# A change to a kernel

A Trainium2 kernel in Tile. Each change is traced through the code before it is run; then its result is given, and at the end why.

## The inputs

The reference program's inputs, by name, type and shape:

~~~text
x: float32 [128, 64, 768]
adj: float32 [128, 64, 64]
L0_gnn_W_left: float32 [768, 768]
L0_gnn_b_left: float32 [768]
L0_gnn_W_self: float32 [768, 768]
L0_gnn_b_self: float32 [768]
L0_gnn_W_right: float32 [768, 768]
L0_gnn_b_right: float32 [768]
L0_gnn_gamma: float32 [768]
L0_gnn_beta: float32 [768]
L1_gnn_Wq: float32 [768, 768]
L1_gnn_bq: float32 [768]
L1_gnn_Wk: float32 [768, 768]
L1_gnn_bk: float32 [768]
L1_gnn_Wv: float32 [768, 768]
L1_gnn_bv: float32 [768]
L1_gnn_beta: float32 []
~~~

## The kernel

This version passes the check below.

~~~python
import math
from contextlib import ExitStack
import concourse.bass as bass
import concourse.tile as tile
from concourse import mybir
from concourse.masks import make_identity
from concourse._compat import with_exitstack
F32 = mybir.dt.float32
AF = mybir.ActivationFunctionType
ALU = mybir.AluOpType
AX = mybir.AxisListType
PSUM = bass.MemoryType.PSUM
P = 128
B, L, D = 128, 64, 768
H, HD = 12, 64
KC = D // P
HALF = D // 2
T = 2
NTOK = T * P
NBLK = B * L // NTOK
NHG = 3
GF = D // NHG
MASKED = -9000000000000000.0
@with_exitstack
def gnn_two_layers(ctx: ExitStack, tc, x, adj, wl, bl, ws, bs, wr, br, gamma, beta,
                   wq, bq, wk, bk, wv, bv, abeta, out):
    nc = tc.nc
    const = ctx.enter_context(tc.tile_pool(name="const", bufs=1))
    xp = ctx.enter_context(tc.tile_pool(name="xp", bufs=2))
    p2 = ctx.enter_context(tc.tile_pool(name="p2", bufs=2))
    p1 = ctx.enter_context(tc.tile_pool(name="p1", bufs=1))
    st = ctx.enter_context(tc.tile_pool(name="st", bufs=3))
    ps_proj = ctx.enter_context(tc.tile_pool(name="ps_proj", bufs=2, space=PSUM))
    ps_tr = ctx.enter_context(tc.tile_pool(name="ps_tr", bufs=2, space=PSUM))
    ps_mm = ctx.enter_context(tc.tile_pool(name="ps_mm", bufs=2, space=PSUM))
    ps_sc = ctx.enter_context(tc.tile_pool(name="ps_sc", bufs=1, space=PSUM))
    x_t = x.rearrange("b l d -> (b l) d").rearrange("(n t p) d -> n p t d", t=T, p=P)
    adj_t = adj.rearrange("b l m -> (b l) m").rearrange("(n t p) m -> n p t m", t=T, p=P)
    out_t = out.rearrange("b l d -> (b l) d").rearrange("(n t p) d -> n p t d", t=T, p=P)
    blocks = {}
    def load(n):
        xt = xp.tile([P, T, D], F32, tag="x", name=f"x_{n}")
        at = xp.tile([P, T, L], F32, tag="adj", name=f"adj_{n}")
        nc.sync.dma_start(out=xt, in_=x_t[n])
        nc.sync.dma_start(out=at, in_=adj_t[n])
        blocks[n] = {"x": xt, "adj": at}
    load(0)
    def weight(w, name):
        t = const.tile([P, KC, D], F32, tag=name, name=name)
        nc.sync.dma_start(out=t, in_=w.rearrange("(c p) e -> p c e", p=P))
        return t
    def row(v, name):
        t = const.tile([P, D], F32, tag=name, name=name)
        nc.scalar.dma_start(out=t, in_=v.partition_broadcast(P))
        return t
    def column(v, name):
        t = const.tile([P, KC], F32, tag=name, name=name)
        nc.scalar.dma_start(out=t, in_=v.rearrange("(c p) -> p c", p=P))
        return t
    w_l0 = [weight(wl, "wl"), weight(wr, "wr"), weight(ws, "ws")]
    b_l0 = [row(bl, "bl"), row(br, "br"), row(bs, "bs")]
    gamma_b = row(gamma, "gamma")
    beta_b = row(beta, "beta")
    wq_s, wk_s, wv_s = weight(wq, "wq"), weight(wk, "wk"), weight(wv, "wv")
    bq_c, bk_c = column(bq, "bq"), column(bk, "bk")
    bv_b = row(bv, "bv")
    abeta_c = const.tile([P, 1], F32, tag="abeta", name="abeta")
    nc.scalar.dma_start(out=abeta_c, in_=abeta.partition_broadcast(P))
    ident = const.tile([P, P], F32, tag="ident", name="ident")
    make_identity(nc, ident)
    ident_g = const.tile([P, L], F32, tag="ident_g", name="ident_g")
    nc.vector.tensor_add(ident_g, ident[:, 0:L], ident[:, L:P])
    own = const.tile([P, 2, L], F32, tag="own", name="own")
    nc.vector.memset(own, 0.0)
    nc.vector.memset(own[0:L, 0, :], 1.0)
    nc.vector.memset(own[L:P, 1, :], 1.0)
    tri = const.tile([P, 2, P], F32, tag="tri", name="tri")
    nc.gpsimd.memset(tri, 1.0)
    for s, sign in enumerate((1, -1)):
        nc.gpsimd.affine_select(
            out=tri[:, s, :], in_=tri[:, s, :], compare_op=ALU.is_gt, fill=0.0,
            base=0, pattern=[[-sign, P]], channel_multiplier=sign,
        )
    e_bd = []
    for i in range(2):
        t = const.tile([P, T * 4, P], F32, tag=f"ebd{i}", name=f"ebd{i}")
        nc.gpsimd.memset(t, 0.0)
        e_bd.append(t)
    def transposed(src, xT, t):
        for c0 in range(0, KC, 3):
            ps = ps_tr.tile([P, 4, P], F32, tag="tr", name="ps_x")
            for c in range(3):
                nc.tensor.transpose(ps[:, c, :], src[:, t, (c0 + c) * P : (c0 + c + 1) * P], ident)
            nc.scalar.copy(xT[:, c0 : c0 + 3, t * P : (t + 1) * P], ps[:, 0:3, :])
    def moments(v, eps):
        stats = st.tile([P, 2, 6], F32, tag="stats", name="stats")
        for h in range(2):
            nc.vector.bn_stats(stats[:, h, :], v[:, h * HALF : (h + 1) * HALF])
        mv = st.tile([P, 2], F32, tag="mv", name="mv")
        nc.vector.bn_aggr(mv, stats.rearrange("p h s -> p (h s)"))
        std = st.tile([P, 1], F32, tag="std", name="std")
        nc.vector.tensor_scalar_add(std, mv[:, 1:2], eps)
        nc.scalar.activation(std, std, AF.Sqrt)
        rstd = st.tile([P, 1], F32, tag="rstd", name="rstd")
        nc.vector.reciprocal(rstd, std)
        return mv[:, 0:1], rstd
    def attention0(n):
        blk = blocks[n]
        xt, at = blk["x"], blk["adj"]
        xT = p2.tile([P, KC, NTOK], F32, tag="xT", name=f"hT_{n}")
        blk["hT"] = xT
        for t in range(T):
            transposed(xt, xT, t)
        u = ps_mm.tile([P, T, L], F32, tag="mm", name=f"u_{n}")
        for t in range(T):
            for g in range(2):
                tok = slice(t * P + g * L, t * P + (g + 1) * L)
                for c in range(KC):
                    nc.tensor.matmul(u[g * L : (g + 1) * L, t, :], lhsT=xT[:, c, tok], rhs=xT[:, c, tok],
                                     start=(c == 0), stop=(c == KC - 1))
        def bc(v):
            return v[:, :, None].to_broadcast([P, T, L])
        mx = st.tile([P, T], F32, tag="mx0", name="mx0")
        nc.vector.tensor_reduce(mx, u, AX.X, ALU.max)
        a = p2.tile([P, T, L], F32, tag="a", name=f"a_{n}")
        nc.vector.tensor_tensor(a, u, bc(mx), ALU.subtract)
        nc.scalar.activation(a, a, AF.Exp, scale=1.0 / math.sqrt(D))
        z = st.tile([P, T], F32, tag="z0", name="z0")
        nc.vector.tensor_reduce(z, a, AX.X, ALU.add)
        rz = st.tile([P, T], F32, tag="rz0", name="rz0")
        nc.vector.reciprocal(rz, z)
        nc.vector.tensor_tensor(a, a, bc(rz), ALU.mult)
        nc.vector.tensor_tensor(a, a, at, ALU.mult)
        d = st.tile([P, T], F32, tag="d0", name="d0")
        nc.vector.tensor_reduce(d, a, AX.X, ALU.add)
        nc.vector.tensor_scalar_add(d, d, 1e-10)
        rd = st.tile([P, T], F32, tag="rd0", name="rd0")
        nc.vector.reciprocal(rd, d)
        nc.vector.tensor_tensor(a, a, bc(rd), ALU.mult)
        tmp = p1.tile([P, T, L], F32, tag="dg_t", name="dg_t")
        nc.vector.tensor_tensor(tmp, a, ident_g[:, None, :].to_broadcast([P, T, L]), ALU.mult)
        dg = st.tile([P, T], F32, tag="dg", name=f"dg_{n}")
        nc.vector.tensor_reduce(dg, tmp, AX.X, ALU.add)
        abd = p1.tile([P, T, 2, L], F32, tag="abd", name="abd")
        for t in range(T):
            nc.vector.tensor_tensor(abd[:, t], a[:, t : t + 1, :].to_broadcast([P, 2, L]), own, ALU.mult)
        aps = ps_tr.tile([P, 4, P], F32, tag="tr", name="ps_a")
        for t in range(T):
            nc.tensor.transpose(aps[:, t, :], abd[:, t].rearrange("p g m -> p (g m)"), ident)
        aT = p1.tile([P, T, 2, P], F32, tag="aT", name=f"aT_{n}")
        for s in range(2):
            nc.vector.tensor_tensor(aT[:, :, s, :], aps[:, 0:T, :],
                                    tri[:, s : s + 1, :].to_broadcast([P, T, P]), ALU.mult)
        blk["aT"], blk["dg"] = aT, dg
        m8 = p2.tile([P, T, L], F32, tag="m8", name=f"m8_{n}")
        nc.vector.tensor_scalar(m8, at, 0.0, 1.0 / math.sqrt(HD), ALU.is_gt, ALU.mult)
        add = p2.tile([P, T, L], F32, tag="add", name=f"add_{n}")
        off = p1.tile([P, T, L], F32, tag="off", name="off")
        nc.vector.tensor_scalar(off, at, 0.0, MASKED, ALU.is_le, ALU.mult)
        nc.vector.tensor_scalar(add, at, 0.0, abeta_c, ALU.max, ALU.mult)
        nc.vector.tensor_add(add, add, off)
        blk["m8"], blk["add"] = m8, add
    def layer0(n, t):
        blk = blocks[n]
        xt, hT, aT, dg = blk["x"], blk["hT"], blk["aT"], blk["dg"]
        o = p1.tile([P, D], F32, tag="o", name=f"o_{n}_{t}")
        for h in range(2):
            cols = slice(h * HALF, (h + 1) * HALF)
            hid = []
            for w, b, nm in zip(w_l0, b_l0, ("hl", "hr", "hs")):
                ps = ps_proj.tile([P, 512], F32, tag="proj", name=f"ps_{nm}")
                for c in range(KC):
                    nc.tensor.matmul(ps[:, 0:HALF], lhsT=hT[:, c, t * P : (t + 1) * P], rhs=w[:, c, cols],
                                     start=(c == 0), stop=(c == KC - 1))
                hv = p2.tile([P, HALF], F32, tag=nm, name=nm)
                nc.vector.tensor_tensor(hv, ps[:, 0:HALF], b[:, cols], ALU.add)
                hid.append(hv)
            ps = ps_mm.tile([P, 512], F32, tag="mm", name="ps_ctx")
            for s in range(2):
                nc.tensor.matmul(ps[:, 0:HALF], lhsT=aT[:, t, s, :], rhs=hid[s], start=(s == 0), stop=(s == 1))
            nc.vector.scalar_tensor_tensor(o[:, cols], hid[2], dg[:, t : t + 1], ps[:, 0:HALF], ALU.mult, ALU.add)
        mean, rstd = moments(o, 1e-12)
        nc.vector.scalar_tensor_tensor(o, o, mean, gamma_b, ALU.subtract, ALU.mult)
        nc.vector.scalar_tensor_tensor(o, o, rstd, beta_b, ALU.mult, ALU.add)
        nc.vector.scalar_tensor_tensor(o, o, 0.0, xt[:, t, :], ALU.max, ALU.add)
        mean, rstd = moments(o, 1e-5)
        nc.vector.tensor_scalar(xt[:, t, :], o, mean, rstd, ALU.subtract, ALU.mult)
    def values(n):
        blk = blocks[n]
        xT = p2.tile([P, KC, NTOK], F32, tag="xT", name=f"xT_{n}")
        v = p1.tile([P, T, D], F32, tag="v", name=f"v_{n}")
        blk["xT"], blk["v"] = xT, v
        for t in range(T):
            transposed(blk["x"], xT, t)
            for h in range(2):
                cols = slice(h * HALF, (h + 1) * HALF)
                ps = ps_proj.tile([P, 512], F32, tag="proj", name="ps_v")
                for c in range(KC):
                    nc.tensor.matmul(ps[:, 0:HALF], lhsT=xT[:, c, t * P : (t + 1) * P], rhs=wv_s[:, c, cols],
                                     start=(c == 0), stop=(c == KC - 1))
                nc.vector.tensor_tensor(v[:, t, cols], ps[:, 0:HALF], bv_b[:, cols], ALU.add)
    def scores(n, hg):
        blk = blocks[n]
        qk = []
        for w, b, nm in ((wq_s, bq_c, "q"), (wk_s, bk_c, "k")):
            ps = ps_proj.tile([P, 2, NTOK], F32, tag="proj", name=f"ps_{nm}")
            r = p1.tile([P, 2, NTOK], F32, tag=nm, name=nm)
            for c in range(2):
                e = 2 * hg + c
                for k in range(KC):
                    nc.tensor.matmul(ps[:, c, :], lhsT=w[:, k, e * P : (e + 1) * P], rhs=blk["xT"][:, k, :],
                                     start=(k == 0), stop=(k == KC - 1))
            for c in range(2):
                e = 2 * hg + c
                nc.scalar.activation(r[:, c, :], ps[:, c, :], AF.Identity, bias=b[:, e : e + 1])
            qk.append(r)
        q, k = qk
        s = p1.tile([P, T, 2, 2, L], F32, tag="s", name="s")
        sc = [ps_sc.tile([P, T, 2, L], F32, tag=f"sc{r}", name=f"sc{r}") for r in range(2)]
        for t in range(T):
            for c in range(2):
                for r in range(2):
                    rows = slice(r * HD, (r + 1) * HD)
                    for g in range(2):
                        tok = slice(t * P + g * L, t * P + (g + 1) * L)
                        nc.tensor.matmul(sc[r][g * L : (g + 1) * L, t, c, :], lhsT=q[rows, c, tok],
                                         rhs=k[rows, c, tok], start=True, stop=True)
        m8, add = blk["m8"], blk["add"]
        for r in range(2):
            nc.vector.tensor_tensor(s[:, :, :, r, :], sc[r], m8[:, :, None, :].to_broadcast([P, T, 2, L]), ALU.mult)
        s4 = s.rearrange("p t c r m -> p t (c r) m")
        s8 = s.rearrange("p t c r m -> p (t c r) m")
        nc.vector.tensor_tensor(s4, s4, add[:, :, None, :].to_broadcast([P, T, 4, L]), ALU.add)
        mx = st.tile([P, T * 4], F32, tag="mx1", name="mx1")
        nc.vector.tensor_reduce(mx, s8, AX.X, ALU.max)
        nc.vector.tensor_tensor(s8, s8, mx[:, :, None].to_broadcast([P, T * 4, L]), ALU.subtract)
        e = e_bd[(n * NHG + hg) % 2]
        for g in range(2):
            rows = slice(g * L, (g + 1) * L)
            nc.scalar.activation(e[rows, :, rows], s8[rows], AF.Exp)
        z = st.tile([P, T * 4], F32, tag="z1", name="z1")
        nc.vector.tensor_reduce(z, e, AX.X, ALU.add)
        rz = st.tile([P, T * 4], F32, tag="rz1", name="rz1")
        nc.vector.reciprocal(rz, z)
        return n, hg, e, rz
    def attend(n, hg, e, rz):
        blk = blocks[n]
        xt, v = blk["x"], blk["v"]
        eT = p2.tile([P, T * 4, P], F32, tag="eT", name="eT")
        for t in range(T):
            ps = ps_tr.tile([P, 4, P], F32, tag="tr", name="ps_e")
            for j in range(4):
                nc.tensor.transpose(ps[:, j, :], e[:, 4 * t + j, :], ident)
            nc.scalar.copy(eT[:, 4 * t : 4 * t + 4, :], ps)
        y = ps_mm.tile([P, T * 4, HD], F32, tag="mm", name="ps_y")
        for t in range(T):
            for j in range(4):
                f = (4 * hg + j) * HD
                nc.tensor.matmul(y[:, 4 * t + j, :], lhsT=eT[:, 4 * t + j, :], rhs=v[:, t, f : f + HD],
                                 start=True, stop=True)
        ys = p2.tile([P, T, GF], F32, tag="ys", name="ys")
        nc.vector.tensor_tensor(ys.rearrange("p t (j d) -> p (t j) d", d=HD), y,
                                rz[:, :, None].to_broadcast([P, T * 4, HD]), ALU.mult)
        res = xt[:, :, hg * GF : (hg + 1) * GF]
        nc.vector.tensor_add(res, res, ys)
    def finish(n):
        xt = blocks[n]["x"]
        for t in range(T):
            mean, rstd = moments(xt[:, t, :], 1e-5)
            nc.vector.tensor_scalar(xt[:, t, :], xt[:, t, :], mean, rstd, ALU.subtract, ALU.mult)
        nc.sync.dma_start(out=out_t[n], in_=xt)
        del blocks[n]
    attention0(0)
    pending = None
    for n in range(NBLK):
        if n + 1 < NBLK:
            load(n + 1)
        layer0(n, 0)
        if pending is not None:
            attend(*pending)
            finish(n - 1)
            pending = None
        layer0(n, 1)
        if n + 1 < NBLK:
            attention0(n + 1)
        values(n)
        for hg in range(NHG):
            part = scores(n, hg)
            if pending is not None:
                attend(*pending)
            pending = part
    attend(*pending)
    finish(NBLK - 1)
_INS = ["x", "adj", "L0_gnn_W_left", "L0_gnn_b_left", "L0_gnn_W_self", "L0_gnn_b_self", "L0_gnn_W_right",
        "L0_gnn_b_right", "L0_gnn_gamma", "L0_gnn_beta", "L1_gnn_Wq", "L1_gnn_bq", "L1_gnn_Wk", "L1_gnn_bk",
        "L1_gnn_Wv", "L1_gnn_bv", "L1_gnn_beta"]
_TRANSPOSED = ("L0_gnn_W_left", "L0_gnn_W_self", "L0_gnn_W_right")
def kernel(**inputs):
    import numpy as _np
    import concourse.bacc as _bacc
    import concourse.tile as _tile
    from concourse import mybir as _mybir
    from concourse.bass_utils import run_bass_kernel_spmd as _run
    nc = _bacc.Bacc("TRN2", target_bir_lowering=False, num_devices=1)
    arrays, args = {}, []
    for name in _INS:
        a = _np.asarray(inputs[name])
        if name in _TRANSPOSED:
            a = a.T
        a = _np.ascontiguousarray(a).reshape(a.shape or (1,))
        arrays[f"in_{name}_dram"] = a
        args.append(nc.dram_tensor(f"in_{name}_dram", a.shape, _mybir.dt.from_np(a.dtype), kind="ExternalInput").ap())
    out = nc.dram_tensor("out_0_dram", (B, L, D), F32, kind="ExternalOutput").ap()
    with _tile.TileContext(nc) as tc:
        gnn_two_layers(tc, *args, out)
    r = _run(nc, [arrays], core_ids=[0])
    return r.results[0]["out_0_dram"]
~~~

## The check

Each version is built for the chip and then run in the instruction-level simulator with its race detector on. The run must end, and the outputs must be finite and agree with the reference within bounds. A version can fail by a data race, a semaphore race, a deadlock, NaN or inf, wrong values, a read of memory that it has not written, or a refusal by the build. The simulator fills memory that was never written with NaN and refuses most reads of bytes that still belong to an earlier tile. Tile gives a tile its slot at its first write; tiles of one tag take their slots in the order in which the code first writes them, while other ready work may be reordered; a deadlock over slots is found when the kernel is built. The race detector takes semaphore waits and drains, with what follows from them, as order. Queue order serves between TensorE's matmuls and transposes, except in the row-tile case below; on another engine it does not order a compute instruction's write after an earlier compute instruction's read, whatever the distance. It also counts as data races, when nothing orders them, two engines on one PSUM bank and 32-partition quadrant, reads included; two matmuls from different row tiles of one tiling mode into one bank and quadrant; and two Pool instructions in which different Q7 cores both read or both write the same 16 partitions, the cores being counted from each operand's start partition. A wait on an engine's compute instruction covers its earlier compute instructions. Most reads of SBUF or PSUM bytes last written under another tensor's name are refused, padding included.

## Change 1, to the kernel above

~~~diff
--- before.py
+++ after.py
@@ -19,6 +19,7 @@
 NTOK = T * P
 NBLK = B * L // NTOK
 NHG = 3
+HP = H // 2
 GF = D // NHG
 MASKED = -9000000000000000.0
 @with_exitstack
@@ -26,7 +27,8 @@
                    wq, bq, wk, bk, wv, bv, abeta, out):
     nc = tc.nc
     const = ctx.enter_context(tc.tile_pool(name="const", bufs=1))
-    xp = ctx.enter_context(tc.tile_pool(name="xp", bufs=2))
+    xp = ctx.enter_context(tc.tile_pool(name="xp", bufs=5))
+    p3 = ctx.enter_context(tc.tile_pool(name="p3", bufs=3))
     p2 = ctx.enter_context(tc.tile_pool(name="p2", bufs=2))
     p1 = ctx.enter_context(tc.tile_pool(name="p1", bufs=1))
     st = ctx.enter_context(tc.tile_pool(name="st", bufs=3))
@@ -34,14 +36,15 @@
     ps_tr = ctx.enter_context(tc.tile_pool(name="ps_tr", bufs=2, space=PSUM))
     ps_mm = ctx.enter_context(tc.tile_pool(name="ps_mm", bufs=2, space=PSUM))
     ps_sc = ctx.enter_context(tc.tile_pool(name="ps_sc", bufs=1, space=PSUM))
-    x_t = x.rearrange("b l d -> (b l) d").rearrange("(n t p) d -> n p t d", t=T, p=P)
+    x_t = x.rearrange("b l d -> (b l) d").rearrange("(n t p) d -> n t p d", t=T, p=P)
     adj_t = adj.rearrange("b l m -> (b l) m").rearrange("(n t p) m -> n p t m", t=T, p=P)
-    out_t = out.rearrange("b l d -> (b l) d").rearrange("(n t p) d -> n p t d", t=T, p=P)
+    out_t = out.rearrange("b l d -> (b l) d").rearrange("(n t p) d -> n t p d", t=T, p=P)
     blocks = {}
     def load(n):
-        xt = xp.tile([P, T, D], F32, tag="x", name=f"x_{n}")
-        at = xp.tile([P, T, L], F32, tag="adj", name=f"adj_{n}")
-        nc.sync.dma_start(out=xt, in_=x_t[n])
+        xt = [xp.tile([P, D], F32, tag="x", name=f"x_{n}_{t}") for t in range(T)]
+        at = p2.tile([P, T, L], F32, tag="adj", name=f"adj_{n}")
+        for t in range(T):
+            nc.sync.dma_start(out=xt[t], in_=x_t[n, t])
         nc.sync.dma_start(out=at, in_=adj_t[n])
         blocks[n] = {"x": xt, "adj": at}
     load(0)
@@ -70,27 +73,20 @@
     make_identity(nc, ident)
     ident_g = const.tile([P, L], F32, tag="ident_g", name="ident_g")
     nc.vector.tensor_add(ident_g, ident[:, 0:L], ident[:, L:P])
-    own = const.tile([P, 2, L], F32, tag="own", name="own")
-    nc.vector.memset(own, 0.0)
-    nc.vector.memset(own[0:L, 0, :], 1.0)
-    nc.vector.memset(own[L:P, 1, :], 1.0)
-    tri = const.tile([P, 2, P], F32, tag="tri", name="tri")
-    nc.gpsimd.memset(tri, 1.0)
-    for s, sign in enumerate((1, -1)):
-        nc.gpsimd.affine_select(
-            out=tri[:, s, :], in_=tri[:, s, :], compare_op=ALU.is_gt, fill=0.0,
-            base=0, pattern=[[-sign, P]], channel_multiplier=sign,
-        )
-    e_bd = []
-    for i in range(2):
-        t = const.tile([P, T * 4, P], F32, tag=f"ebd{i}", name=f"ebd{i}")
-        nc.gpsimd.memset(t, 0.0)
-        e_bd.append(t)
+    side = const.tile([P, 2, L], F32, tag="side", name="side")
+    nc.gpsimd.memset(side, 1.0)
+    for half in range(2):
+        for g in range(2):
+            sign = 1 if half == g else -1
+            nc.gpsimd.affine_select(
+                out=side[half * L : (half + 1) * L, g, :], in_=side[half * L : (half + 1) * L, g, :],
+                compare_op=ALU.is_gt, fill=0.0, base=0, pattern=[[-sign, L]], channel_multiplier=sign,
+            )
     def transposed(src, xT, t):
         for c0 in range(0, KC, 3):
             ps = ps_tr.tile([P, 4, P], F32, tag="tr", name="ps_x")
             for c in range(3):
-                nc.tensor.transpose(ps[:, c, :], src[:, t, (c0 + c) * P : (c0 + c + 1) * P], ident)
+                nc.tensor.transpose(ps[:, c, :], src[:, (c0 + c) * P : (c0 + c + 1) * P], ident)
             nc.scalar.copy(xT[:, c0 : c0 + 3, t * P : (t + 1) * P], ps[:, 0:3, :])
     def moments(v, eps):
         stats = st.tile([P, 2, 6], F32, tag="stats", name="stats")
@@ -107,51 +103,50 @@
     def attention0(n):
         blk = blocks[n]
         xt, at = blk["x"], blk["adj"]
-        xT = p2.tile([P, KC, NTOK], F32, tag="xT", name=f"hT_{n}")
+        xT = p3.tile([P, KC, NTOK], F32, tag="xT", name=f"hT_{n}")
         blk["hT"] = xT
         for t in range(T):
-            transposed(xt, xT, t)
+            transposed(xt[t], xT, t)
         u = ps_mm.tile([P, T, L], F32, tag="mm", name=f"u_{n}")
         for t in range(T):
-            for g in range(2):
-                tok = slice(t * P + g * L, t * P + (g + 1) * L)
-                for c in range(KC):
+            for c in range(KC):
+                for g in range(2):
+                    tok = slice(t * P + g * L, t * P + (g + 1) * L)
                     nc.tensor.matmul(u[g * L : (g + 1) * L, t, :], lhsT=xT[:, c, tok], rhs=xT[:, c, tok],
                                      start=(c == 0), stop=(c == KC - 1))
         def bc(v):
             return v[:, :, None].to_broadcast([P, T, L])
         mx = st.tile([P, T], F32, tag="mx0", name="mx0")
         nc.vector.tensor_reduce(mx, u, AX.X, ALU.max)
-        a = p2.tile([P, T, L], F32, tag="a", name=f"a_{n}")
+        a = p1.tile([P, T, L], F32, tag="a", name=f"a_{n}")
         nc.vector.tensor_tensor(a, u, bc(mx), ALU.subtract)
         nc.scalar.activation(a, a, AF.Exp, scale=1.0 / math.sqrt(D))
         z = st.tile([P, T], F32, tag="z0", name="z0")
         nc.vector.tensor_reduce(z, a, AX.X, ALU.add)
-        rz = st.tile([P, T], F32, tag="rz0", name="rz0")
-        nc.vector.reciprocal(rz, z)
-        nc.vector.tensor_tensor(a, a, bc(rz), ALU.mult)
         nc.vector.tensor_tensor(a, a, at, ALU.mult)
         d = st.tile([P, T], F32, tag="d0", name="d0")
         nc.vector.tensor_reduce(d, a, AX.X, ALU.add)
-        nc.vector.tensor_scalar_add(d, d, 1e-10)
+        nc.vector.scalar_tensor_tensor(d, z, 1e-10, d, ALU.mult, ALU.add)
         rd = st.tile([P, T], F32, tag="rd0", name="rd0")
         nc.vector.reciprocal(rd, d)
-        nc.vector.tensor_tensor(a, a, bc(rd), ALU.mult)
+        a2 = p2.tile([P, T, 2, L], F32, tag="a2", name=f"a2_{n}")
+        for c in range(2):
+            nc.vector.tensor_tensor(a2[:, :, c, :], a, bc(rd), ALU.mult)
         tmp = p1.tile([P, T, L], F32, tag="dg_t", name="dg_t")
-        nc.vector.tensor_tensor(tmp, a, ident_g[:, None, :].to_broadcast([P, T, L]), ALU.mult)
+        nc.vector.tensor_tensor(tmp, a2[:, :, 0, :], ident_g[:, None, :].to_broadcast([P, T, L]), ALU.mult)
         dg = st.tile([P, T], F32, tag="dg", name=f"dg_{n}")
         nc.vector.tensor_reduce(dg, tmp, AX.X, ALU.add)
-        abd = p1.tile([P, T, 2, L], F32, tag="abd", name="abd")
-        for t in range(T):
-            nc.vector.tensor_tensor(abd[:, t], a[:, t : t + 1, :].to_broadcast([P, 2, L]), own, ALU.mult)
+        blk["a2"], blk["dg"] = a2, dg
+    def sides(n):
+        blk = blocks[n]
         aps = ps_tr.tile([P, 4, P], F32, tag="tr", name="ps_a")
         for t in range(T):
-            nc.tensor.transpose(aps[:, t, :], abd[:, t].rearrange("p g m -> p (g m)"), ident)
-        aT = p1.tile([P, T, 2, P], F32, tag="aT", name=f"aT_{n}")
-        for s in range(2):
-            nc.vector.tensor_tensor(aT[:, :, s, :], aps[:, 0:T, :],
-                                    tri[:, s : s + 1, :].to_broadcast([P, T, P]), ALU.mult)
-        blk["aT"], blk["dg"] = aT, dg
+            nc.tensor.transpose(aps[:, t, :], blk["a2"][:, t].rearrange("p c m -> p (c m)"), ident)
+        aT = p2.tile([P, T, P], F32, tag="aT", name=f"aT_{n}")
+        nc.vector.tensor_tensor(aT, aps[:, 0:T, :],
+                                side.rearrange("p g l -> p (g l)")[:, None, :].to_broadcast([P, T, P]), ALU.mult)
+        blk["aT"] = aT
+        at = blk["adj"]
         m8 = p2.tile([P, T, L], F32, tag="m8", name=f"m8_{n}")
         nc.vector.tensor_scalar(m8, at, 0.0, 1.0 / math.sqrt(HD), ALU.is_gt, ALU.mult)
         add = p2.tile([P, T, L], F32, tag="add", name=f"add_{n}")
@@ -162,49 +157,64 @@
         blk["m8"], blk["add"] = m8, add
     def layer0(n, t):
         blk = blocks[n]
-        xt, hT, aT, dg = blk["x"], blk["hT"], blk["aT"], blk["dg"]
+        xt, hT, aT, dg = blk["x"][t], blk["hT"], blk["aT"], blk["dg"]
         o = p1.tile([P, D], F32, tag="o", name=f"o_{n}_{t}")
         for h in range(2):
             cols = slice(h * HALF, (h + 1) * HALF)
-            hid = []
+            lr = p2.tile([P, 2, HALF], F32, tag="lr", name="lr")
+            hs = p1.tile([P, HALF], F32, tag="hs", name="hs")
             for w, b, nm in zip(w_l0, b_l0, ("hl", "hr", "hs")):
                 ps = ps_proj.tile([P, 512], F32, tag="proj", name=f"ps_{nm}")
                 for c in range(KC):
                     nc.tensor.matmul(ps[:, 0:HALF], lhsT=hT[:, c, t * P : (t + 1) * P], rhs=w[:, c, cols],
                                      start=(c == 0), stop=(c == KC - 1))
-                hv = p2.tile([P, HALF], F32, tag=nm, name=nm)
-                nc.vector.tensor_tensor(hv, ps[:, 0:HALF], b[:, cols], ALU.add)
-                hid.append(hv)
+                if nm == "hs":
+                    nc.vector.tensor_tensor(hs, ps[:, 0:HALF], b[:, cols], ALU.add)
+                    continue
+                for g in range(2):
+                    rows = slice(g * L, (g + 1) * L)
+                    half = g if nm == "hl" else 1 - g
+                    nc.vector.tensor_tensor(lr[half * L : (half + 1) * L, g, :], ps[rows, 0:HALF],
+                                            b[rows, cols], ALU.add)
             ps = ps_mm.tile([P, 512], F32, tag="mm", name="ps_ctx")
-            for s in range(2):
-                nc.tensor.matmul(ps[:, 0:HALF], lhsT=aT[:, t, s, :], rhs=hid[s], start=(s == 0), stop=(s == 1))
-            nc.vector.scalar_tensor_tensor(o[:, cols], hid[2], dg[:, t : t + 1], ps[:, 0:HALF], ALU.mult, ALU.add)
+            for g in range(2):
+                nc.tensor.matmul(ps[g * L : (g + 1) * L, 0:HALF], lhsT=aT[:, t, g * L : (g + 1) * L],
+                                 rhs=lr[:, g, :], start=True, stop=True)
+            nc.vector.scalar_tensor_tensor(o[:, cols], hs, dg[:, t : t + 1], ps[:, 0:HALF], ALU.mult, ALU.add)
         mean, rstd = moments(o, 1e-12)
         nc.vector.scalar_tensor_tensor(o, o, mean, gamma_b, ALU.subtract, ALU.mult)
         nc.vector.scalar_tensor_tensor(o, o, rstd, beta_b, ALU.mult, ALU.add)
-        nc.vector.scalar_tensor_tensor(o, o, 0.0, xt[:, t, :], ALU.max, ALU.add)
+        nc.vector.scalar_tensor_tensor(o, o, 0.0, xt, ALU.max, ALU.add)
         mean, rstd = moments(o, 1e-5)
-        nc.vector.tensor_scalar(xt[:, t, :], o, mean, rstd, ALU.subtract, ALU.mult)
-    def values(n):
-        blk = blocks[n]
-        xT = p2.tile([P, KC, NTOK], F32, tag="xT", name=f"xT_{n}")
-        v = p1.tile([P, T, D], F32, tag="v", name=f"v_{n}")
-        blk["xT"], blk["v"] = xT, v
-        for t in range(T):
-            transposed(blk["x"], xT, t)
-            for h in range(2):
-                cols = slice(h * HALF, (h + 1) * HALF)
-                ps = ps_proj.tile([P, 512], F32, tag="proj", name="ps_v")
-                for c in range(KC):
-                    nc.tensor.matmul(ps[:, 0:HALF], lhsT=xT[:, c, t * P : (t + 1) * P], rhs=wv_s[:, c, cols],
-                                     start=(c == 0), stop=(c == KC - 1))
-                nc.vector.tensor_tensor(v[:, t, cols], ps[:, 0:HALF], bv_b[:, cols], ALU.add)
+        nc.vector.tensor_scalar(xt, o, mean, rstd, ALU.subtract, ALU.mult)
+    def values(n, t):
+        blk = blocks[n]
+        if t == 0:
+            blk["xT"] = p3.tile([P, KC, NTOK], F32, tag="xT", name=f"xT_{n}")
+            blk["v"] = []
+        xT = blk["xT"]
+        transposed(blk["x"][t], xT, t)
+        v = p3.tile([P, 2, HP, HD], F32, tag="v", name=f"v_{n}_{t}")
+        blk["v"].append(v)
+        for h in range(2):
+            cols = slice(h * HALF, (h + 1) * HALF)
+            ps = ps_proj.tile([P, 512], F32, tag="proj", name="ps_v")
+            for c in range(KC):
+                nc.tensor.matmul(ps[:, 0:HALF], lhsT=xT[:, c, t * P : (t + 1) * P], rhs=wv_s[:, c, cols],
+                                 start=(c == 0), stop=(c == KC - 1))
+            pairs = ps[:, 0:HALF].rearrange("p (j r d) -> p r j d", r=2, d=HD)
+            bias = bv_b[:, cols].rearrange("p (j r d) -> p r j d", r=2, d=HD)
+            for r in range(2):
+                for g in range(2):
+                    rows = slice(g * L, (g + 1) * L)
+                    nc.vector.tensor_tensor(v[r * L : (r + 1) * L, g, h * 3 : (h + 1) * 3, :], pairs[rows, r],
+                                            bias[rows, r], ALU.add)
     def scores(n, hg):
         blk = blocks[n]
         qk = []
         for w, b, nm in ((wq_s, bq_c, "q"), (wk_s, bk_c, "k")):
             ps = ps_proj.tile([P, 2, NTOK], F32, tag="proj", name=f"ps_{nm}")
-            r = p1.tile([P, 2, NTOK], F32, tag=nm, name=nm)
+            r = p2.tile([P, 2, NTOK], F32, tag=nm, name=nm)
             for c in range(2):
                 e = 2 * hg + c
                 for k in range(KC):
@@ -215,7 +225,7 @@
                 nc.scalar.activation(r[:, c, :], ps[:, c, :], AF.Identity, bias=b[:, e : e + 1])
             qk.append(r)
         q, k = qk
-        s = p1.tile([P, T, 2, 2, L], F32, tag="s", name="s")
+        s = p2.tile([P, T, 2, 2, L], F32, tag="s", name="s")
         sc = [ps_sc.tile([P, T, 2, L], F32, tag=f"sc{r}", name=f"sc{r}") for r in range(2)]
         for t in range(T):
             for c in range(2):
@@ -234,63 +244,74 @@
         mx = st.tile([P, T * 4], F32, tag="mx1", name="mx1")
         nc.vector.tensor_reduce(mx, s8, AX.X, ALU.max)
         nc.vector.tensor_tensor(s8, s8, mx[:, :, None].to_broadcast([P, T * 4, L]), ALU.subtract)
-        e = e_bd[(n * NHG + hg) % 2]
-        for g in range(2):
-            rows = slice(g * L, (g + 1) * L)
-            nc.scalar.activation(e[rows, :, rows], s8[rows], AF.Exp)
+        nc.scalar.activation(s8, s8, AF.Exp)
         z = st.tile([P, T * 4], F32, tag="z1", name="z1")
-        nc.vector.tensor_reduce(z, e, AX.X, ALU.add)
+        nc.vector.tensor_reduce(z, s8, AX.X, ALU.add)
         rz = st.tile([P, T * 4], F32, tag="rz1", name="rz1")
         nc.vector.reciprocal(rz, z)
-        return n, hg, e, rz
-    def attend(n, hg, e, rz):
+        blk[hg] = s, rz
+    def attend(n, hg):
         blk = blocks[n]
         xt, v = blk["x"], blk["v"]
-        eT = p2.tile([P, T * 4, P], F32, tag="eT", name="eT")
-        for t in range(T):
-            ps = ps_tr.tile([P, 4, P], F32, tag="tr", name="ps_e")
-            for j in range(4):
-                nc.tensor.transpose(ps[:, j, :], e[:, 4 * t + j, :], ident)
-            nc.scalar.copy(eT[:, 4 * t : 4 * t + 4, :], ps)
-        y = ps_mm.tile([P, T * 4, HD], F32, tag="mm", name="ps_y")
-        for t in range(T):
-            for j in range(4):
-                f = (4 * hg + j) * HD
-                nc.tensor.matmul(y[:, 4 * t + j, :], lhsT=eT[:, 4 * t + j, :], rhs=v[:, t, f : f + HD],
-                                 start=True, stop=True)
-        ys = p2.tile([P, T, GF], F32, tag="ys", name="ys")
-        nc.vector.tensor_tensor(ys.rearrange("p t (j d) -> p (t j) d", d=HD), y,
-                                rz[:, :, None].to_broadcast([P, T * 4, HD]), ALU.mult)
-        res = xt[:, :, hg * GF : (hg + 1) * GF]
-        nc.vector.tensor_add(res, res, ys)
+        e, rz = blk.pop(hg)
+        eT = p2.tile([P, T, 2, P], F32, tag="eT", name="eT")
+        ps = ps_tr.tile([P, 4, P], F32, tag="tr", name="ps_e")
+        for t in range(T):
+            for c in range(2):
+                nc.tensor.transpose(ps[:, 2 * t + c, :], e[:, t, c].rearrange("p r m -> p (r m)"), ident)
+        nc.scalar.copy(eT.rearrange("p t c i -> p (t c) i"), ps)
+        y = [ps_mm.tile([P, T, 2, HD], F32, tag="mm", name=f"ps_y{r}") for r in range(2)]
+        for t in range(T):
+            for c in range(2):
+                for r in range(2):
+                    rows = slice(r * L, (r + 1) * L)
+                    for g in range(2):
+                        cols = slice(g * L, (g + 1) * L)
+                        nc.tensor.matmul(y[r][cols, t, c, :], lhsT=eT[rows, t, c, cols],
+                                         rhs=v[t][rows, g, 2 * hg + c, :], start=True, stop=True)
+        ys = p1.tile([P, T, 2, 2, HD], F32, tag="ys", name="ys")
+        rz5 = rz.rearrange("p (t c r) -> p t c r", t=T, r=2)
+        for r in range(2):
+            nc.vector.tensor_tensor(ys[:, :, :, r, :], y[r], rz5[:, :, :, r : r + 1].to_broadcast([P, T, 2, HD]),
+                                    ALU.mult)
+        for t in range(T):
+            res = xt[t][:, hg * GF : (hg + 1) * GF]
+            nc.vector.tensor_add(res, res, ys[:, t].rearrange("p c r d -> p (c r d)"))
     def finish(n):
-        xt = blocks[n]["x"]
-        for t in range(T):
-            mean, rstd = moments(xt[:, t, :], 1e-5)
-            nc.vector.tensor_scalar(xt[:, t, :], xt[:, t, :], mean, rstd, ALU.subtract, ALU.mult)
-        nc.sync.dma_start(out=out_t[n], in_=xt)
+        for t in range(T):
+            xt = blocks[n]["x"][t]
+            mean, rstd = moments(xt, 1e-5)
+            nc.vector.tensor_scalar(xt, xt, mean, rstd, ALU.subtract, ALU.mult)
+            nc.sync.dma_start(out=out_t[n, t], in_=xt)
         del blocks[n]
     attention0(0)
-    pending = None
+    sides(0)
     for n in range(NBLK):
         if n + 1 < NBLK:
             load(n + 1)
         layer0(n, 0)
-        if pending is not None:
-            attend(*pending)
-            finish(n - 1)
-            pending = None
+        if n > 0:
+            attend(n - 1, 1)
         layer0(n, 1)
         if n + 1 < NBLK:
             attention0(n + 1)
-        values(n)
-        for hg in range(NHG):
-            part = scores(n, hg)
-            if pending is not None:
-                attend(*pending)
-            pending = part
-    attend(*pending)
-    finish(NBLK - 1)
+        if n > 0:
+            scores(n - 1, 2)
+        values(n, 0)
+        if n > 0:
+            attend(n - 1, 2)
+            finish(n - 1)
+        values(n, 1)
+        if n + 1 < NBLK:
+            sides(n + 1)
+        scores(n, 0)
+        scores(n, 1)
+        attend(n, 0)
+    n = NBLK - 1
+    scores(n, 2)
+    attend(n, 1)
+    attend(n, 2)
+    finish(n)
 _INS = ["x", "adj", "L0_gnn_W_left", "L0_gnn_b_left", "L0_gnn_W_self", "L0_gnn_b_self", "L0_gnn_W_right",
         "L0_gnn_b_right", "L0_gnn_gamma", "L0_gnn_beta", "L1_gnn_Wq", "L1_gnn_bq", "L1_gnn_Wk", "L1_gnn_bk",
         "L1_gnn_Wv", "L1_gnn_bv", "L1_gnn_beta"]
~~~

### Trace

1. Hunks in order.
- `HP = 6` is added.
- Pools: `xp` goes to bufs 5; new `p3` with bufs 3; the x and out views become `n t p d`.
- `load`: two [128,768] tiles of tag `x`; `adj` moves to `p2`.
- `own`, `tri`, `e_bd` are removed; `side` [128,2,64] is built by four Pool `affine_select`.
- `transposed` takes a 2-D source.
- `attention0`: `xT` in `p3`, loop order of the `u` matmuls, `a` in `p1`, new `d`, new `a2`; `sides` is split off, `aT` in `p2`.
- `layer0`: new `lr` and `hs`, partition-shifted writes, two context matmuls.
- `values(n,t)`: `v` [128,2,6,64] in `p3`.
- `scores`: `q`, `k`, `s` in `p2`, in-place Exp.
- `attend`: four transposes, two `y` tiles of tag `mm`, `ys` in `p1`.
- `finish` runs per t; the main loop is reordered.

2. SBUF, bytes per partition.
- const: 6×18432 = 110592; 6 rows×3072 = 18432; ident 512, ident_g 256, side 512, bq, bk, abeta about 96. Sum 130400.
- xp: 5×3072 = 15360.
- p3: (6144+3072)×3 = 27648.
- p2: adj 512, a2 1024, aT 1024, m8 512, add 512, lr 3072, q, k, s, eT 2048 each: 14848×2 = 29696.
- p1: a, dg_t, off 1536; o 3072; hs 1536; ys 2048: 8192.
- st: 12 tags × 3 × about 32 = 1152.

Total about 212448. The old code on the same count: const 130400 − 512 + 512 + 1024 + 8192 = 139616; xp 7168; p2 (6144+1536+4608+4096+2048)×2 = 36864; p1 512+1024+2048+512+3072+6144+6144 = 19456; st 1250; total about 204350. The Trainium skill, SBUF — State Buffer, gives 224 KiB less a 16 KiB scratch, about 208 KiB = 212992. The margin is a few hundred bytes: it fits, narrowly, if small tiles pad to 32 bytes a partition. PSUM stays at proj 2, tr 2, mm 2, sc 2 = 8 banks; each `y[r]` is 1024 bytes in its own bank.

3. Tag `x`, 5 slots, iteration n. Blocks n−1 and n hold 4 slots. `load(n+1)` takes the fifth for t=0; t=1 must wait for a release of block n−1, which comes with the output DMA in `finish(n - 1)`. Its first reader is `transposed(xt[1], xT, 1)` in `attention0(n + 1)`, written before `finish(n - 1)`. For n=0 only blocks 0 and 1 exist (4 slots); n=1 is the first tight trip: `x_2_1` waits for `x_0_0`.

4. Can `finish(0)` complete before `x_2_1` is loaded? `finish(0)` reads `x_0_t` after `res` is updated by `attend(0, 2)`. `attend(0, 2)` writes `ps_e` of tag `tr` and `y[0]`, `y[1]` of tag `mm`. The code order of `tr` tiles in iteration 1 is: `ps_e` of `attend(0,1)`, four `ps_x` of `attention0(2)` (two for t=0, two for t=1), two `ps_x` of `values(1,0)`, then `ps_e` of `attend(0,2)`. Tiles of one tag are first written in code order. The third `ps_x` of `attention0(2)` is first written by `nc.tensor.transpose(ps[:, 0, :], src[...])` with src = `x_2_1`. So `ps_e` of `attend(0,2)` follows a write that needs `x_2_1`.

The same holds on tag `mm`: `u_2` is first written before `y` of `attend(0,2)`. Its first matmul needs only t=0 of `hT_2`, but `u_2` is released only after `tensor_reduce(mx, u, ...)` and the subtraction, which read t=1 too. With 2 slots, `y[0]` and `y[1]` are both filled in the interleaved loop while `u_2` holds a slot; `y[0]` can finish and release first, so this tag alone would not block.

5. Is any `x` slot free earlier? Tiles of tag `x` in order: `x_0_0, x_0_1, x_1_0, x_1_1, x_2_0` fill five slots. Both tiles of block 0 are last read by `dma_start(out=out_t[n, t], in_=xt)` in `finish(0)`. Block 1 lives until `finish(1)`. `x_2_0` lives until `finish(2)`. None is released before `finish(0)`. The cycle closes:
- load of `x_2_1` needs the release of `x_0_0`;
- that needs `finish(0)`, which needs `tensor_add(res, res, ys...)` of `attend(0,2)`;
- that needs `eT`, which needs `ps_e`;
- `ps_e` is first written after the `ps_x` of `attention0(2)` for t=1;
- that needs `x_2_1`.

Reordering of other ready work cannot break it, since the `tr` order is fixed. In the old loop `finish(n - 1)` stood before `attention0(n + 1)`, so no such cycle existed. This is a slot deadlock, found at build, on every schedule.

6. Other tags, briefly. `xT` with 3 slots: `hT_{n+1}` is written while `xT_{n-1}` (read by `scores(n-1,2)`) and `hT_n` are held; `hT_n` is released after `layer0(n,1)`, then `xT_n` fits. `v` with 3 slots: `v_{n-1}` ×2 plus `v_n_0`; `v_n_1` comes after `attend(n-1,2)`. `s` with 2 slots: in iteration n, s(n−1,1) is freed by `attend(n-1,1)` before s(n−1,2); s(n,0), s(n,1) follow `attend(n-1,2)`; in the tail s(31,2) takes the slot freed by `attend(31,0)`. `m8`/`add` n+1 are written after `scores(n-1,2)` has freed n−1. `adj` n+1 needs adj n−1, freed in `sides(n-1)`. All of these close.

7. The `u` matmuls interleave g=0 and g=1 groups in one bank. g=0 writes quadrants 0–1, g=1 quadrants 2–3. The Trainium skill, PSUM — Partial Sum Buffer, states that groups in different quadrants of one bank are independent; t=1's start clears bits only after t=0's group has ended. In `attend` row tiles r=0 and r=1 go to separate tiles `y[r]`, hence separate banks.

8. Values. `a2` holds two copies; the transpose gives `aps[(c,m), (g,l)] = a[g,l,m]`. `side[half, g]` keeps m>l when half==g, m<l otherwise, provided the channel index counts from the slice start; the Trainium skill does not say how it counts for the slice at partition 64. `lr[half, g]` holds hl when half==g and hr otherwise, matching the old pairing of s=0 with hl. `d = z·1e-10 + Σ a·adj` equals the old form scaled by z. `v[r·64+m, g, 3h+j]` is head 2(3h+j)+r; `attend` reads pair `2*hg+c`, head 4hg+2c+r, matching the `(c r d)` columns of `res`. All four (r,g) blocks of `v` and `lr` are written before use.

9. Partition-shifted writes such as `lr[64:128, 0, :]` from `ps[0:64]` have one PSUM and one SBUF input on the same rows; only the output start differs. The Pool selects on `side[64:128]` read and write the same slice, while the earlier `memset` counts cores from partition 0; a run-time matter that lies behind the build.

10. Ranking. The slot cycle of steps 4–5 is certain from n=1 and is met at build. An SBUF refusal is possible only if padding eats the margin of a few hundred bytes, and could be reported first. The doubts of steps 8–9 need a run. The forecast is a deadlock found when the kernel is built.

Verdict before the run: it deadlocks (chance of passing: 5 in 100).

### Result

The version deadlocked.

~~~text
DeadlockException: Deadlock detected!
Tile x_2_1_696 (needed by I-699, InstDMACopy from kernel.py::47) is waiting for a slot of tag 'x' of pool 'xp' (bufs=5); all of that tag's slots are held by x_0_0_85, x_0_1_86, x_1_0_212, x_1_1_213, x_2_0_695.
Tile adj_4_1955 (needed by I-1958, InstDMACopy from kernel.py::48) is waiting for a slot of tag 'adj' of pool 'p2' (bufs=2); all of that tag's slots are held by adj_2_697, adj_3_1326.
Tile m8_3_1792 (needed by I-1793, InstTensorScalarPtr from kernel.py::151) is waiting for a slot of tag 'm8' of pool 'p2' (bufs=2); all of that tag's slots are held by m8_1_534, m8_2_1163.
Tile add_3_1794 (needed by I-1797, InstTensorScalarPtr from kernel.py::155) is waiting for a slot of tag 'add' of pool 'p2' (bufs=2); all of that tag's slots are held by add_1_536, add_2_1165.
If the tiles on a line above must be live at the same time, raise bufs= for their tag or give some of them another tag.
  line 335, in kernel: with _tile.TileContext(nc) as tc:
~~~

## Trying a fix

Steps 3 to 5 of the trace found this cycle. The message's x_2_1 is the load they name, and its five holders x_0_0, x_0_1, x_1_0, x_1_1, x_2_0 are step 5's list. The repair must place finish(n - 1) before attention0(n + 1).

~~~diff
--- before.py
+++ after.py
@@ -294,6 +294,4 @@
             attend(n - 1, 1)
         layer0(n, 1)
-        if n + 1 < NBLK:
-            attention0(n + 1)
         if n > 0:
             scores(n - 1, 2)
@@ -302,4 +300,6 @@
             attend(n - 1, 2)
             finish(n - 1)
+        if n + 1 < NBLK:
+            attention0(n + 1)
         values(n, 1)
         if n + 1 < NBLK:
~~~

The `tr` and `mm` tiles of attend(n - 1, 2) now precede those that need the late x tile, so finish(n - 1) can free it. Tag xT now takes xT_n before hT_{n+1}; xT_{n-1} is freed by scores(n - 1, 2), so three slots serve. No space is added, whereas a sixth x slot costs 3072 bytes against a margin of a few hundred. The untested `side` selects and partition-shifted writes remain the main risk. Chance of passing: 82 in 100.

The patched version passed the check.

The pass confirms that the new order breaks the slot cycle that stopped the build, and that `side` and the shifted writes hold in the check; it was not run on a chip. The patch cures the fault. It gives up writing `attention0(n + 1)` ahead of `scores(n - 1, 2)`, `values(n, 0)` and `attend(n - 1, 2)` in the code. "The repair must place" is too strong: a sixth `x` slot, with room freed elsewhere, would also break the cycle by the code.

## Why change 1 failed

The check's own rule decides the case: tiles of one tag are first written in code order, so reordering other ready work cannot bring `ps_e` of tag `tr` forward. The original loop ran `finish(n - 1)` before `attention0(n + 1)`, so two blocks of `x` sufficed; the changed order needed three, which is six tiles, and `xp` has five slots.

On a chip. The build stops while the instructions are being ordered, so no program exists and nothing reaches a chip.

The trace in hindsight. Steps 4 and 5 decided it. Step 4's remark that `y[0]` can finish and release first holds only if Tile moves the later matmuls into `y[0]` ahead of the first write of `y[1]`. Ready work may be reordered, and the runs do not test the point. Step 2 is false in "xp 7168" for the old code: that pool held (6144+512)×2 = 13312 bytes, which makes the old total about 210500, not 204350. Its 12 tags of `st` are right, but `stats` takes 48 bytes, and the padding was a guess. Neither run reports a lack of space. The patched version keeps the lines doubted in steps 8 and 9, and its pass settles them for the simulator only.

To carry over. When a change moves the step that releases a tile (here `finish`) behind the first use of the next block's load, count the tiles of that tag that must be live together and compare the count with its slots. If a tile must wait for a slot, test whether the releasing step depends by any path on that tile; one such path is the write order of a shared tag such as `tr`.
